# A change to a kernel

A Trainium2 kernel in raw Bass. Each change is traced through the code before it is run; then its result is given, and at the end why.

## The inputs

From the reference program:

~~~python
kernel_name = 'mk_recurrent_d1_jaxref_r8_f4af7a'
~~~

The reference program's inputs, by name, type and shape:

~~~text
L0_attn_x: float32 [4, 256, 512]
L0_attn_wq: float32 [512, 4096]
L0_attn_wk: float32 [512, 1024]
L0_attn_wv: float32 [512, 1024]
L0_attn_wo: float32 [4096, 512]
L0_ffn_w1: int32 [5504, 64]
L0_ffn_s1: float32 [11008]
L0_ffn_w2: int32 [5504, 64]
L0_ffn_s2: float32 [11008]
L0_ffn_w3: int32 [5504, 64]
L0_ffn_s3: float32 [11008]
~~~

## The kernel

This version passes the check below. Parts that the changes do not touch are left out, as marked.

~~~python
from contextlib import ExitStack
import numpy as np
import concourse.bass as bass
from concourse import mybir
B, SEQ, D = 4, 256, 512
HD, NQ, NKV = 128, 32, 8
GH = NQ // NKV
HALF = HD // 2
F = 1376
GROUP = 64
P = 128
TOK = B * SEQ
NT = TOK // P
DT = D // P
IT = 512
FT = -(-F // P)
FR = F - (FT - 1) * P
PK = DT * P
FP = FT * P
EPS = 1e-5
SM = float(HD) ** -0.5
NEG = -3.0e38
TOP = 3.0e38
RING = 5
CHUNKS = 6 + GH
ALL_W = CHUNKS * NKV
ALL_Y = NT * NKV
C_COS, C_SIN, C_MASK, C_ID, C_W = 0, SEQ, 2 * SEQ, 2 * SEQ + 3 * P, 2 * SEQ + 4 * P
def build(nc, x, wq, wk, wv, wo, w13, s13, w2, s2, const, shifts, out):
    f32, f32r, i32 = mybir.dt.float32, mybir.dt.float32r, mybir.dt.int32
    ALU, ACT = mybir.AluOpType, mybir.ActivationFunctionType
# ... lines 32 to 37 left out
    with ctx:
        def sb(name, shape, dt, at=ctx):
            return at.enter_context(nc.sbuf_tensor(name, shape, dt))
        def sem(name):
            return ctx.enter_context(nc.semaphore(name))
        gate = sb("gate", [P, NT, D], f32)
        cst = sb("cst", [P, C_W], f32)
        cos, sin = cst[:, C_COS:C_COS + SEQ], cst[:, C_SIN:C_SIN + SEQ]
        mask, ident = cst[:, C_MASK:C_MASK + 3 * P], cst[:, C_ID:C_ID + P]
        raw = sb("raw", [P, RING, D], f32)
        xh = sb("xh", [P, DT, TOK], f32r)
        xl = sb("xl", [P, DT, TOK], f32r)
        main = ctx.enter_context(ExitStack())
        ffn = ctx.enter_context(ExitStack())
        W13h = sb("W13h", [P, 2, 2, DT, P], f32r, ffn)
        W13l = sb("W13l", [P, 2, 2, DT, P], f32r, ffn)
        pk = sb("pk", [P, 2, 2, PK], i32, ffn)
        sc = sb("sc", [P, 2, 2, PK], f32, ffn)
        nib = sb("nib", [P, 2, PK], i32, ffn)
        W13 = sb("W13", [P, 2, PK], f32, ffn)
        act_h = sb("act_h", [P, 2, IT], f32, ffn)
        pk2 = sb("pk2", [P, 2, D], i32, ffn)
        sc2 = sb("sc2", [P, 2, D], f32, ffn)
        nib2 = sb("nib2", [P, D], i32, ffn)
        W2 = sb("W2", [P, 2, D], f32, ffn)
        shc = sb("shc", [P, 4], i32, ffn)
        stat = sb("stat", [P, NT, 6], f32, ffn)
        mv = sb("mv", [P, NT, 2], f32, ffn)
        std = sb("std", [P, 4, NT], f32, ffn)
        early = ffn.enter_context(ExitStack())
        xn = sb("xn", [P, NT, D], f32, early)
        early.close()
# ... lines 70 to 98 left out
        bank = [ctx.enter_context(nc.psum_tensor(f"bank{i}", [P, 512], f32)) for i in range(8)]
        S_B, PJ_B, T_B, O_B = bank[0:2], bank[2:4], bank[4:6], bank[6:8]
        X_B = (0, 1, 6, 7, 0, 1, 6, 7)
        F_B = (7, 6, 1, 0)
        const_in, id_in, shift_in, out_done = sem("const_in"), sem("id_in"), sem("shift_in"), sem("out_done")
        x_in = [sem(f"x_in{i}") for i in range(NT)]
        w13_in = [[sem(f"w13_in{i}{m}") for m in range(2)] for i in range(2)]
        w2_in = [sem(f"w2_in{i}") for i in range(2)]
        raw_in = [sem(f"raw_in{i}") for i in range(RING)]
        stats_done, mv_done, ln_small, std_done = (
            sem("stats_done"), sem("mv_done"), sem("ln_small"), sem("std_done"))
        xn_done, xT_ps, xh_done, xl_done = sem("xn_done"), sem("xT_ps"), sem("xh_done"), sem("xl_done")
        nib_done, W13_done, W13h_done, W13l_first, W13l_done = (
            sem("nib_done"), sem("W13_done"), sem("W13h_done"), sem("W13l_first"), sem("W13l_done"))
        nib2_done, W2_done, W2h_done, W2l_done = (
            sem("nib2_done"), sem("W2_done"), sem("W2h_done"), sem("W2l_done"))
        ab_ps, silu_done, h_done, hh_done, hl_done = (
            sem("ab_ps"), sem("silu_done"), sem("h_done"), sem("hh_done"), sem("hl_done"))
        ffn_ps, ffn_read, gate_done = sem("ffn_ps"), sem("ffn_read"), sem("gate_done")
        scores_ps, masked, exp_done, rinv_done, probs_done = (
            sem("scores_ps"), sem("masked"), sem("exp_done"), sem("rinv_done"), sem("probs_done"))
        proj_ps, cos_done, swapped, sin_done, rope_done = (
            sem("proj_ps"), sem("cos_done"), sem("swapped"), sem("sin_done"), sem("rope_done"))
# ... lines 122 to 129 left out
        def wait(eng, s, value):
            if isinstance(value, int) and value <= 0:
                return
            eng.wait_ge(s, value)
        def cnt(per, g, bp, c):
            return 2 * per * g + (per * bp + c)
        def turn(t, half):
            return 2 * half + t if t < 2 else 2 * t + half
        def second(ap):
            return ap.rearrange("p (b t n) -> p b t n", b=2, t=2)[:, :, 1, :]
        def spread(ap, *sizes):
            return ap.to_broadcast(list(sizes))
        block = ctx.enter_context(nc.Block())
        def wo_chunk(g, h):
            return CHUNKS * g + (6 + h)
        def in_chunk(g, c):
            return CHUNKS * g + c
        @block.sync
        def _(sp):
            def load_x(i):
                sp.dma_start(xn[:, i, :], x_v[:, i, :]).then_inc(x_in[i], 16)
            def load13(t, m):
                wait(sp, W13_done, 2 * t + m - 3)
                s = t % 2
                for half in range(2):
                    rows = slice(half * HALF, half * HALF + HALF)
                    sp.dma_start(pk[rows, s, m, :], w13[:, t, m, :]).then_inc(w13_in[s][m], 16)
                    sp.dma_start(sc[rows, s, m, :], s13[half, t, m:m + 1, :].to_broadcast([HALF, PK])) \
                        .then_inc(w13_in[s][m], 16)
            def load2(t):
                wait(sp, W2_done, t - 1)
                sp.dma_start(pk2[:, t % 2, :], w2[t]).then_inc(w2_in[t % 2], 16)
                sp.dma_start(sc2[:, t % 2, :], s2[t]).then_inc(w2_in[t % 2], 16)
            for i in range(4):
                load_x(i)
            sp.dma_start(ident, const[:, C_ID:C_ID + P]).then_inc(id_in, 16)
            for i in range(4, NT):
                load_x(i)
            for m in range(2):
                load13(1, m)
            sp.dma_start(shc[:, :], shifts).then_inc(shift_in, 16)
            load2(0)
            for m in range(2):
                load13(2, m)
            load2(1)
            sp.dma_start(cst[:, 0:C_ID], const[:, 0:C_ID]).then_inc(const_in, 16)
            for t in range(3, FT):
                for m in range(2):
                    load13(t, m)
                load2(t - 1)
            load2(FT - 1)
            def load_in(w, g, c):
                src = (wk_v, wv_v)[c][:, :, bass.ds(g * HD, HD)] if c < 2 else \
                    wq_v[:, :, bass.ds(g * (GH * HD) + (c - 2) * HD, HD)]
                s = w if isinstance(w, int) else c + CHUNKS
                sp.dma_start(raw[:, s % RING, :].rearrange("p (t n) -> p t n", t=DT), src) \
                    .then_inc(raw_in[s % RING], 16)
            for c in range(6):
                wait(sp, wl_done, c - RING + 1)
                load_in(c, 0, c)
            def group_loads(g, last):
                for h in range(GH):
                    wait(sp, wl_done, wo_chunk(g, h) - RING + 1)
                    sp.dma_start(raw[:, (6 + h) % RING, :], wo[bass.ds(g * (GH * HD) + h * HD, HD), :]) \
                        .then_inc(raw_in[(6 + h) % RING], 16)
                if not last:
                    for c in range(6):
                        wait(sp, wl_done, in_chunk(g + 1, c) - RING + 1)
                        load_in(None, g + 1, c)
# ... lines 199 to 217 left out
        def _(pool):
            def w13_first(t, m):
                pool.wait_ge(W13h_done, 2 * t + m + 1)
                nc.gpsimd.tensor_tensor(W13l[:, t, m].rearrange("p t n -> p (t n)"), W13[:, m, :],
                                        W13h[:, t, m].rearrange("p t n -> p (t n)").bitcast(f32),
                                        ALU.subtract).then_inc(W13l_first, 1)
            def hid_lo(t, half):
                n = turn(t, half)
                pool.wait_ge(hh_done, n + 1)
                cols = slice(half * IT, half * IT + IT)
                nc.gpsimd.tensor_tensor(hl[:, t % 4, cols], act_h[:, n % 2, :], hh[:, t % 4, cols].bitcast(f32),
                                        ALU.subtract).then_inc(hl_done, 1)
            def w2_lo(t):
                pool.wait_ge(W2h_done, t + 1)
                nc.gpsimd.tensor_tensor(W2l[:, t, :], W2[:, t % 2, :], W2h[:, t, :].bitcast(f32),
                                        ALU.subtract).then_inc(W2l_done, 1)
            for t in range(2):
                for m in range(2):
                    w13_first(t, m)
            hid_lo(0, 0)
            hid_lo(1, 0)
            hid_lo(0, 1)
            w2_lo(0)
            hid_lo(1, 1)
            w2_lo(1)
            for t in range(2, FT - 1):
                hid_lo(t, 0)
                w2_lo(t)
                hid_lo(t, 1)
            w2_lo(FT - 1)
            def w_lo(w, slot, hi, lo):
                pool.wait_ge(wh_done, w + 1)
                nc.gpsimd.tensor_tensor(lo, raw[:, slot, :], hi.bitcast(f32), ALU.subtract).then_inc(wl_done, 1)
            def flat(ap):
                return ap.rearrange("p t n -> p (t n)")
            def lo_in(g, c):
                w_lo(in_chunk(g, c), c % RING, flat(wih[:, c]), flat(wil[:, c]))
            def lo_wo(g, h):
                w_lo(wo_chunk(g, h), (6 + h) % RING, woh[:, h, :], wol[:, h, :])
            def sin_part(g, bp, c):
                s = (5 * bp + c) % 2
                pool.wait_ge(swapped, cnt(5, g, bp, c + 1))
                v = swap[:, s, :].rearrange("p (b n) -> p b n", b=2)
                nc.gpsimd.tensor_tensor(v, v, spread(sin.unsqueeze(1), P, 2, SEQ), ALU.mult).then_inc(sin_done, 1)
                pool.wait_ge(sin_done, cnt(5, g, bp, c + 1))
                pool.wait_ge(cos_done, cnt(5, g, bp, c + 1))
                dst = q[:, c - 1, :] if c else k[:, bp, :]
                nc.gpsimd.tensor_tensor(dst, dst, swap[:, s, :], ALU.add).then_inc(rope_done, 1)
            pool.wait_ge(ab_ps, 4 * FT)
            for c in range(6):
                lo_in(0, c)
            hid_lo(10, 0)
            hid_lo(10, 1)
            pool.wait_ge(const_in, 16)
            for c in range(5):
                sin_part(0, 0, c)
            def rest(t):
                pool.wait_ge(acc_done, 8 * (NKV - 2) + t + 1)
                pool.wait_ge(gate_done, NT)
                nc.gpsimd.tensor_tensor(acc[:, t, :], acc[:, t, :], gate[:, t, :], ALU.mult).then_inc(rest_mul, 1)
                w = ALL_W + t
                pool.wait_ge(rest_mul, t + 1)
                pool.wait_ge(raw_in[w % RING], 16 * (w // RING + 1))
                nc.gpsimd.tensor_tensor(acc[:, t, :], acc[:, t, :], raw[:, w % RING, :], ALU.add) \
                    .then_inc(rest_done, 1)
            def add_rest(t):
                pool.wait_ge(acc_done, 8 * (NKV - 1) + t + 1)
                nc.gpsimd.tensor_tensor(gate[:, t, :], gate[:, t, :], acc[:, t, :], ALU.add).then_inc(final, 1)
            def step(g, bp, last):
                ng, nbp = (g, 1) if bp == 0 else (g + 1, 0)
                more = not (last and bp == 1)
# ... lines 289 to 308 left out
                if nxt:
                    for c in range(6):
                        lo_in(g + 1, c)
            def group(g, last=False):
                step(g, 0, last)
                step(g, 1, last)
            group(0)
            with pool.Fori(1, NKV - 1) as g:
                group(g)
            group(NKV - 1, True)
        @block.scalar
        def _(act):
            def load13_first(m):
                for half in range(2):
                    rows = slice(half * HALF, half * HALF + HALF)
                    act.dma_start(pk[rows, 0, m, :], w13[:, 0, m, :]).then_inc(w13_in[0][m], 16)
                    act.dma_start(sc[rows, 0, m, :], s13[half, 0, m:m + 1, :].to_broadcast([HALF, PK])) \
                        .then_inc(w13_in[0][m], 16)
            def root(part):
                act.wait_ge(ln_small, 5 * part + 1)
                cols = slice(4 * part, 4 * part + 4)
                nc.scalar.activation(std[:, 1, cols], std[:, 0, cols], ACT.Sqrt).then_inc(std_done, 1)
            def x_hi(i):
                act.wait_ge(xT_ps, i + 1)
                nc.scalar.activation(xh[:, :, i * P:(i + 1) * P],
                                     bank[X_B[i]][:, :].rearrange("p (t n) -> p t n", t=DT),
                                     ACT.Copy).then_inc(xh_done, 1)
            def w13_hi(t, m):
                act.wait_ge(W13_done, 2 * t + m + 1)
                if t > 1:
                    act.wait_ge(ab_ps, 2 * turn(t - 2, 1) + 2)
                nc.scalar.activation(W13h[:, t % 2, m].rearrange("p t n -> p (t n)"), W13[:, m, :],
                                     ACT.Copy).then_inc(W13h_done, 1)
            def silu(t, half):
                n = turn(t, half)
                act.wait_ge(ab_ps, 2 * n + 1)
                wait(act, hl_done, n - 1)
                nc.scalar.activation(act_h[:, n % 2, :], bank[2 + 2 * (n % 2)][:, :], ACT.Silu).then_inc(silu_done, 1)
            def hid_hi(t, half):
                n = turn(t, half)
                act.wait_ge(h_done, n + 1)
                wait(act, ffn_ps, NT * (t // 2 - 1))
                nc.scalar.activation(hh[:, t % 4, half * IT:half * IT + IT], act_h[:, n % 2, :],
                                     ACT.Copy).then_inc(hh_done, 1)
            def w2_hi(t):
                act.wait_ge(W2_done, t + 1)
                nc.scalar.activation(W2h[:, t, :], W2[:, t % 2, :], ACT.Copy).then_inc(W2h_done, 1)
            load13_first(0)
            load13_first(1)
            w13_hi(0, 0)
            root(0)
            for i in range(4):
                x_hi(i)
            w13_hi(0, 1)
            w13_hi(1, 0)
            w13_hi(1, 1)
            root(1)
            silu(0, 0)
            for i in range(4, NT):
                x_hi(i)
            hid_hi(0, 0)
            silu(1, 0)
            hid_hi(1, 0)
            silu(0, 1)
            hid_hi(0, 1)
            w13_hi(2, 0)
            w13_hi(2, 1)
            w2_hi(0)
            silu(1, 1)
            hid_hi(1, 1)
            w13_hi(3, 0)
            w13_hi(3, 1)
            w2_hi(1)
            for t in range(2, FT - 1):
                silu(t, 0)
                hid_hi(t, 0)
                silu(t, 1)
                hid_hi(t, 1)
                if t + 2 < FT:
                    w13_hi(t + 2, 0)
                    w13_hi(t + 2, 1)
                w2_hi(t)
            silu(10, 0)
            silu(10, 1)
            w2_hi(10)
            def w_hi(slot, use, hi):
                act.wait_ge(raw_in[slot], 16 * use)
                nc.scalar.activation(hi, raw[:, slot, :], ACT.Copy).then_inc(wh_done, 1)
            def hi_in(g, c):
                wait(act, proj_ps, cnt(6, g, -1, c + 1))
                w_hi(c % RING, 2 * g + (c // RING + 1), wih[:, c].rearrange("p t n -> p (t n)"))
            def hi_wo(g, h):
                wait(act, y_ps, 8 * g)
                w_hi((6 + h) % RING, 2 * g + ((6 + h) // RING + 1), woh[:, h, :])
            def halves(g, bp, c):
                a = 5 * bp + c
                act.wait_ge(proj_ps, cnt(6, g, bp, (c + 2 if c else 1)))
                wait(act, rope_done, cnt(5, g, bp, c - 1))
                src = PJ_B[(c + 1 if c else 0) % 2]
                nc.scalar.activation(swap[0:HALF, a % 2, :], src[HALF:P, :], ACT.Copy)
                nc.scalar.activation(swap[HALF:P, a % 2, :], src[0:HALF, :], ACT.Copy).then_inc(swapped, 1)
            def kq_hi(g, bp, c):
                act.wait_ge(rope_done, cnt(5, g, bp, c + 1))
                if c:
                    nc.scalar.activation(qh[:, c - 1], second(q[:, c - 1]), ACT.Copy).then_inc(khq_done, 1)
                else:
                    wait(act, scores_ps, cnt(8, g, bp, -8))
                    nc.scalar.activation(kh[:, bp, :], k[:, bp, :], ACT.Copy).then_inc(khq_done, 1)
            def v_out(g, bp):
                act.wait_ge(proj_ps, cnt(6, g, bp, 2))
                wait(act, v_ps, cnt(1, g, bp, 0))
                nc.scalar.activation(vT[:, :], PJ_B[1][:, :], ACT.Copy).then_inc(vT_done, 1)
            def v_hi(g, bp, t_bank):
                act.wait_ge(v_ps, cnt(1, g, bp, 1))
                wait(act, o_ps, cnt(4, g, bp, -4))
                nc.scalar.activation(vh[:, bp].rearrange("p t n -> p (t n)"), t_bank[:, :],
                                     ACT.Copy).then_inc(vh_done, 1)
            def exps(g, bp, b, h):
                s = 4 * b + h
                act.wait_ge(masked, cnt(8, g, bp, s + 1))
                for i, (c0, c1) in enumerate(((0, P), (P, 3 * P))):
                    e = nc.scalar.activation(probs[:, s, c0:c1], probs[:, s, c0:c1], ACT.Exp,
                                             bias=nmx[:, s, i:i + 1], scale=-1.0, accum_out=rsum[:, s, i:i + 1])
                e.then_inc(exp_done, 1)
            def p_hi(g, bp, b, r):
                j = 4 * b + r
                act.wait_ge(pT_ps, cnt(6, g, bp, 3 * b + r + 1))
                wait(act, o_ps, cnt(4, g, bp, 2 * b))
                nc.scalar.activation(ph[:, r, :], T_B[(7 * bp + j) % 2][:, :], ACT.Copy).then_inc(ph_done, 1)
            def o_hi(g, bp, j):
                act.wait_ge(o_ps, cnt(4, g, bp, j + 1))
                wait(act, y_ps, cnt(4, g, bp, j - 3))
                nc.scalar.activation(oh[:, j].rearrange("p h n -> p (h n)"), O_B[j % 2][:, :],
                                     ACT.Copy).then_inc(oh_done, 1)
            act.wait_ge(ab_ps, 4 * FT)
            for c in range(6):
                hi_in(0, c)
            hid_hi(10, 0)
            hid_hi(10, 1)
            halves(0, 0, 0)
            v_out(0, 0)
            for t in range(NT):
                act.wait_ge(ffn_read, 5 * NT + t + 1)
                nc.scalar.activation(gate[:, t, :], gate[:, t, :], ACT.Silu).then_inc(gate_done, 1)
            halves(0, 0, 1)
# ... lines 454 to 459 left out
            for h in range(GH):
                exps(0, 0, 0, h)
            def step(g, bp, last):
                ng, nbp = (g, 1) if bp == 0 else (g + 1, 0)
                more = not (last and bp == 1)
# ... lines 465 to 516 left out
                if nxt:
                    for c in range(6):
                        hi_in(g + 1, c)
            def group(g, last=False):
                step(g, 0, last)
                step(g, 1, last)
# ... lines 523 to 526 left out
        @block.vector
        def _(dve):
            def stats(i):
                dve.wait_ge(x_in[i], 16)
                nc.vector.bn_stats(stat[:, i, :], xn[:, i, :]).then_inc(stats_done, 1)
            def scales(part):
                tiles = range(4 * part, 4 * part + 4)
                for i in tiles:
                    dve.wait_ge(stats_done, i + 1)
                    nc.vector.bn_aggr(mv[:, i, :], stat[:, i, :]).then_inc(mv_done, 1)
                dve.wait_ge(mv_done, tiles[-1] + 1)
                v, r0, r, t = [std[:, n, 4 * part:4 * part + 4] for n in (0, 1, 2, 3)]
                nc.vector.tensor_scalar(v, mv[:, tiles[0]:tiles[-1] + 1, 1], EPS, None, ALU.add) \
                    .then_inc(ln_small, 1)
                dve.wait_ge(std_done, part + 1)
                nc.vector.reciprocal(r, r0).then_inc(ln_small, 1)
                dve.wait_ge(ln_small, 5 * part + 2)
                nc.vector.tensor_tensor(t, r, r, ALU.mult).then_inc(ln_small, 1)
                dve.wait_ge(ln_small, 5 * part + 3)
                nc.vector.scalar_tensor_tensor(out=r0, in0=t, scalar=-0.5, in1=v, op0=ALU.mult,
                                               op1=ALU.mult).then_inc(ln_small, 1)
                dve.wait_ge(ln_small, 5 * part + 4)
                nc.vector.scalar_tensor_tensor(out=t, in0=r0, scalar=1.5, in1=r, op0=ALU.add,
                                               op1=ALU.mult).then_inc(ln_small, 1)
                dve.wait_ge(ln_small, 5 * part + 5)
            def norm(i):
                nc.vector.tensor_scalar(xn[:, i, :], xn[:, i, :], mv[:, i, 0:1], std[:, 3, i:i + 1],
                                        ALU.subtract, ALU.mult).then_inc(xn_done, 1)
            def x_lo(i):
                dve.wait_ge(xh_done, i + 1)
                cols = slice(i * P, (i + 1) * P)
                nc.vector.tensor_tensor(xl[:, :, cols], bank[X_B[i]][:, :].rearrange("p (t n) -> p t n", t=DT),
                                        xh[:, :, cols].bitcast(f32), ALU.subtract).then_inc(xl_done, 1)
            def dequant13(t, m):
                s = t % 2
                dve.wait_ge(w13_in[s][m], 64 * (t // 2 + 1))
                if 1 <= t <= 2:
                    dve.wait_ge(W13l_first, 2 * t + m - 1)
                wait(dve, W13_done, 2 * t + m)
                nc.vector.tensor_scalar(nib[0:HALF, m, :], pk[0:HALF, s, m, :], 4, None, ALU.arith_shift_right)
                nc.vector.tensor_scalar(nib[HALF:P, m, :], pk[HALF:P, s, m, :], 28, 28, ALU.logical_shift_left,
                                        ALU.arith_shift_right).then_inc(nib_done, 1)
                dve.wait_ge(nib_done, 2 * t + m + 1)
                nc.vector.tensor_tensor(W13[:, m, :], nib[:, m, :], sc[:, s, m, :], ALU.mult).then_inc(W13_done, 1)
            def w13_lo(t, m):
                dve.wait_ge(W13h_done, 2 * t + m + 1)
                nc.vector.tensor_tensor(W13l[:, t % 2, m].rearrange("p t n -> p (t n)"), W13[:, m, :],
                                        W13h[:, t % 2, m].rearrange("p t n -> p (t n)").bitcast(f32),
                                        ALU.subtract).then_inc(W13l_done, 1)
            def hid(t, half):
                n = turn(t, half)
                dve.wait_ge(silu_done, n + 1)
                dve.wait_ge(ab_ps, 2 * n + 2)
                nc.vector.tensor_tensor(act_h[:, n % 2, :], act_h[:, n % 2, :], bank[3 + 2 * (n % 2)][:, :],
                                        ALU.mult).then_inc(h_done, 1)
            def dequant2(t):
                s = t % 2
                dve.wait_ge(w2_in[s], 32 * (t // 2 + 1))
                wait(dve, W2_done, t)
                nc.vector.tensor_tensor(nib2[:, :].rearrange("p (e j) -> p e j", j=4),
                                        pk2[:, s, :].rearrange("p (e j) -> p e j", j=4),
                                        spread(shc[:, :].unsqueeze(1), P, P, 4), ALU.logical_shift_left) \
                    .then_inc(nib2_done, 1)
                dve.wait_ge(nib2_done, 2 * t + 1)
                nc.vector.tensor_scalar(nib2[:, :], nib2[:, :], 28, None, ALU.arith_shift_right) \
                    .then_inc(nib2_done, 1)
                dve.wait_ge(nib2_done, 2 * t + 2)
                wait(dve, W2l_done, t - 1)
                nc.vector.tensor_tensor(W2[:, s, :], nib2[:, :], sc2[:, s, :], ALU.mult).then_inc(W2_done, 1)
            def ffn_add(u):
                for i in range(NT):
                    dve.wait_ge(ffn_ps, 8 * u + (i + 1))
                    src = bank[F_B[i % 4]][:, :]
                    if u == 0:
                        nc.vector.tensor_copy(gate[:, i, :], src).then_inc(ffn_read, 1)
                    else:
                        dve.wait_ge(ffn_read, 8 * u + (i - 7))
                        nc.vector.tensor_tensor(gate[:, i, :], gate[:, i, :], src, ALU.add).then_inc(ffn_read, 1)
            stats(0)
            stats(1)
            stats(2)
            dequant13(0, 0)
            stats(3)
            scales(0)
            for i in range(4):
                norm(i)
            for i in range(4):
                x_lo(i)
            dequant13(0, 1)
            dequant13(1, 0)
            stats(4)
            stats(5)
            dequant13(1, 1)
            stats(6)
            stats(7)
            scales(1)
            for i in range(4, NT):
                norm(i)
            hid(0, 0)
            for i in range(4, NT):
                x_lo(i)
            dequant13(2, 0)
            dequant13(2, 1)
            dve.wait_ge(shift_in, 16)
            dequant2(0)
            hid(1, 0)
            hid(0, 1)
            w13_lo(2, 0)
            w13_lo(2, 1)
            dequant13(3, 0)
            dequant13(3, 1)
            dequant2(1)
            hid(1, 1)
            w13_lo(3, 0)
            w13_lo(3, 1)
            for t in range(2, FT):
                if t + 2 < FT:
                    dequant13(t + 2, 0)
                hid(t, 0)
                if t + 2 < FT:
                    dequant13(t + 2, 1)
                dequant2(t)
                hid(t, 1)
                if t + 2 < FT:
                    w13_lo(t + 2, 0)
                    w13_lo(t + 2, 1)
                if t % 2 == 0:
                    ffn_add(t // 2 - 1)
            def cos_part(g, bp, c):
                dve.wait_ge(swapped, cnt(5, g, bp, c + 1))
                if c == 0:
                    wait(dve, scores_ps, cnt(8, g, bp, -8))
                dst = q[:, c - 1, :] if c else k[:, bp, :]
                nc.vector.tensor_tensor(dst.rearrange("p (b n) -> p b n", b=2),
                                        PJ_B[(c + 1 if c else 0) % 2][:, :].rearrange("p (b n) -> p b n", b=2),
                                        spread(cos.unsqueeze(1), P, 2, SEQ), ALU.mult).then_inc(cos_done, 1)
            def kq_lo(g, bp, c):
                dve.wait_ge(khq_done, cnt(5, g, bp, c + 1))
                if c:
                    nc.vector.tensor_tensor(ql[:, c - 1], second(q[:, c - 1]), qh[:, c - 1].bitcast(f32),
                                            ALU.subtract).then_inc(klq_done, 1)
                else:
                    nc.vector.tensor_tensor(kl[:, bp, :], k[:, bp, :], kh[:, bp, :].bitcast(f32),
                                            ALU.subtract).then_inc(klq_done, 1)
            def masking(g, bp, b, h0):
                wait(dve, pT_ps, cnt(6, g, bp, 3 * b - 3))
# ... lines 673 to 681 left out
            def normalise(g, bp, b, h):
                s = 4 * b + h
                dve.wait_ge(exp_done, cnt(8, g, bp, s + 1))
                nc.vector.reciprocal(rinv[:, s, :], rsum[:, s, :]).then_inc(rinv_done, 1)
                dve.wait_ge(rinv_done, cnt(8, g, bp, s + 1))
                for i, (c0, c1) in enumerate(((0, P), (P, 3 * P))):
                    m = nc.vector.tensor_scalar(probs[:, s, c0:c1], probs[:, s, c0:c1], rinv[:, s, i:i + 1], None,
                                                ALU.mult)
                m.then_inc(probs_done, 1)
            def p_lo(g, bp, b, r):
                dve.wait_ge(ph_done, cnt(6, g, bp, 3 * b + r + 1))
                nc.vector.tensor_tensor(pl[:, r, :], T_B[(7 * bp + 4 * b + r) % 2][:, :], ph[:, r, :].bitcast(f32),
                                        ALU.subtract).then_inc(pl_done, 1)
            def v_lo(g, bp, t_bank):
                dve.wait_ge(vh_done, cnt(1, g, bp, 1))
                nc.vector.tensor_tensor(vl[:, bp].rearrange("p t n -> p (t n)"), t_bank[:, :],
                                        vh[:, bp].rearrange("p t n -> p (t n)").bitcast(f32),
                                        ALU.subtract).then_inc(vl_done, 1)
            def o_lo(g, bp, j):
                dve.wait_ge(oh_done, cnt(4, g, bp, j + 1))
                nc.vector.tensor_tensor(ol[:, j].rearrange("p h n -> p (h n)"), O_B[j % 2][:, :],
                                        oh[:, j].rearrange("p h n -> p (h n)").bitcast(f32),
                                        ALU.subtract).then_inc(ol_done, 1)
            def accumulate(g, bp, t):
                dve.wait_ge(y_ps, cnt(4, g, bp, t + 1))
                wait(dve, acc_done, cnt(4, g, bp, t - 7))
                a, o = acc[:, 4 * bp + t, :], O_B[t % 2][:, :]
                if isinstance(g, int) and g == 0:
                    nc.vector.tensor_copy(a, o).then_inc(acc_done, 1)
                else:
                    nc.vector.tensor_tensor(a, a, o, ALU.add).then_inc(acc_done, 1)
# ... lines 713 to 811 left out
            def group(g, last=False):
                step(g, 0, last)
                step(g, 1, last)
# ... lines 815 to 819 left out
        def _(pe):
            def three(out_, pairs, ahead=None):
                n = len(pairs)
                for i, (sh, sl, mh, ml) in enumerate(pairs):
                    if ahead and i in ahead:
                        ahead[i]()
                    nc.tensor.matmul(out_, sh, mh, start=(i == 0), stop=False)
                    nc.tensor.matmul(out_, sh, ml, start=False, stop=False)
                    m = nc.tensor.matmul(out_, sl, mh, start=False, stop=(i == n - 1))
                return m
            pe.wait_ge(id_in, 16)
            def x_turn(i):
                pe.wait_ge(xn_done, i + 1)
                wait(pe, xl_done, i - 3)
                for d in range(DT):
                    m = nc.tensor.transpose(bank[X_B[i]][:, d * P:(d + 1) * P], xn[:, i, d * P:(d + 1) * P], ident)
                m.then_inc(xT_ps, 1)
            def w13_mult(t, half, m, ahead=None):
                n, s = turn(t, half), t % 2
                wait(pe, h_done, n - 1)
                if t < 2:
                    pe.wait_ge(xl_done, 4 * half + 4)
                    pe.wait_ge(W13l_first, 2 * t + m + 1)
                else:
                    pe.wait_ge(W13l_done, 2 * t + m - 3)
                cols = slice(half * IT, half * IT + IT)
                three(bank[2 + 2 * (n % 2) + m][:, :],
                      [(W13h[:, s, m, d, :], W13l[:, s, m, d, :], xh[:, d, cols], xl[:, d, cols])
                       for d in range(DT)], ahead).then_inc(ab_ps, 1)
            def w13_tile(t):
                for half in range(2):
                    for m in range(2):
                        w13_mult(t, half, m)
            def w2_mult(u, pair):
                pe.wait_ge(W2l_done, min(2 * u + 2, FT))
                pe.wait_ge(hl_done, 4 * u + 2 * len(pair))
                for i in range(NT):
                    wait(pe, ffn_read, 8 * u + (i - 3))
                    cols = slice(i * P, (i + 1) * P)
                    three(bank[F_B[i % 4]][:, :],
                          [(hh[:, (2 * u + e) % 4, cols], hl[:, (2 * u + e) % 4, cols], W2h[:, 2 * u + e, :],
                            W2l[:, 2 * u + e, :]) for e in pair]).then_inc(ffn_ps, 1)
            for i in range(4):
                x_turn(i)
            w13_mult(0, 0, 0)
            w13_mult(0, 0, 1)
            w13_mult(1, 0, 0)
            x_turn(4)
            x_turn(5)
            w13_mult(1, 0, 1, {2: lambda: x_turn(6), 3: lambda: x_turn(7)})
            for t in range(2):
                w13_mult(t, 1, 0)
                w13_mult(t, 1, 1)
            w13_tile(2)
            w2_mult(0, (0, 1))
            for u in range(1, FT // 2):
                w13_tile(2 * u + 1)
                w13_tile(2 * u + 2)
                w2_mult(u, (0, 1))
            def project(g, bp, c, ahead=None):
                if bp == 0:
                    pe.wait_ge(wl_done, in_chunk(g, c) + 1)
                if c == 3:
                    wait(pe, vT_done, cnt(1, g, bp, 1))
                else:
                    r = {0: -1, 1: 0, 2: 1, 4: 2, 5: 3}[c]
                    wait(pe, cos_done, cnt(5, g, bp, r))
                cols = slice(bp * IT, bp * IT + IT)
                three(PJ_B[c % 2][:, :],
                      [(wih[:, c, d, :], wil[:, c, d, :], xh[:, d, cols], xl[:, d, cols])
                       for d in range(DT)], ahead).then_inc(proj_ps, 1)
            def v_turn(g, bp, t_bank):
                pe.wait_ge(vT_done, cnt(1, g, bp, 1))
                for t in range(IT // P):
                    i = nc.tensor.transpose(t_bank[:, t * P:(t + 1) * P], vT[:, t * P:(t + 1) * P], ident)
                i.then_inc(v_ps, 1)
# ... lines 896 to 937 left out
            def out_project(g, bp, t, early=False):
                pe.wait_ge(ol_done, cnt(4, g, bp, t + 1 if t > 1 or early else t + 3))
                if t > 1:
                    pe.wait_ge(acc_done, cnt(4, g, bp, t - 1))
                if bp == 0 and t == 0:
                    pe.wait_ge(wl_done, wo_chunk(g, GH - 1) + 1)
                three(O_B[t % 2][:, :], [(oh[:, t, h, :], ol[:, t, h, :], woh[:, h, :], wol[:, h, :])
                                         for h in range(GH)]).then_inc(y_ps, 1)
# ... lines 946 to 1017 left out
            def group(g, last=False):
                step(g, 0, last)
                step(g, 1, last)
# ... lines 1021 to 1046 left out
def laid2(w, s):
    flat = np.arange(D)[None, :] * F + np.arange(F)[:, None]
    wt, st = np.zeros((FP, D), np.int32), np.zeros((FP, D), np.float32)
    wt[:F] = w[flat // P, flat % GROUP]
    st[:F] = s[flat // GROUP]
    return wt.reshape(FT, P, D), st.reshape(FT, P, D)
def shift_counts():
    first = (np.arange(4)[None, :] * F + np.arange(P)[:, None]) % P < GROUP
    return np.where(first, 24, 28).astype(np.int32)
def kernel(**inputs):
    import numpy as _np
    import concourse.bacc as _bacc
    from concourse import mybir as _mybir
    from concourse.bass_utils import run_bass_kernel_spmd as _run
    nc = _bacc.Bacc("TRN2", target_bir_lowering=False, num_devices=1)
    own = {n: _np.asarray(a) for n, a in inputs.items()}
    w13, s13 = laid13((own["L0_ffn_w1"], own["L0_ffn_w3"]), (own["L0_ffn_s1"], own["L0_ffn_s3"]))
    w2, s2 = laid2(own["L0_ffn_w2"], own["L0_ffn_s2"])
    arrays, args = {}, []
    for name, a in [(n, own["L0_attn_" + n]) for n in ("x", "wq", "wk", "wv", "wo")] + [
            ("w13", w13), ("s13", s13), ("w2", w2), ("s2", s2), ("constants", constants()),
            ("shifts", shift_counts())]:
        a = _np.ascontiguousarray(a)
        arrays[f"in_{name}"] = a
        args.append(nc.dram_tensor(f"in_{name}", a.shape, _mybir.dt.from_np(a.dtype), kind="ExternalInput").ap())
    args.append(nc.dram_tensor("out_0", (B, SEQ, D), _mybir.dt.float32, kind="ExternalOutput").ap())
    build(nc, *args)
    r = _run(nc, [arrays], core_ids=[0])
    return r.results[0]["out_0"]
~~~

## The check

Each version is built for the chip and then run in the instruction-level simulator with its race detector on. The run must end, and the outputs must be finite and agree with the reference within bounds. A version can fail by a data race, a semaphore race, a deadlock, NaN or inf, wrong values, a read of memory that it has not written, or a refusal by the build. The simulator fills memory that was never written with NaN and refuses most reads of bytes that still belong to an earlier tile.

## Change 1, to the kernel above

~~~diff
--- before.py
+++ after.py
@@ -60,7 +60,8 @@
         sc2 = sb("sc2", [P, 2, D], f32, ffn)
         nib2 = sb("nib2", [P, D], i32, ffn)
         W2 = sb("W2", [P, 2, D], f32, ffn)
-        shc = sb("shc", [P, 4], i32, ffn)
+        shc = sb("shc", [P, 6], i32, ffn)
+        warm = sb("warm", [P, 2], f32, ffn)
         stat = sb("stat", [P, NT, 6], f32, ffn)
         mv = sb("mv", [P, NT, 2], f32, ffn)
         std = sb("std", [P, 4, NT], f32, ffn)
@@ -112,6 +113,7 @@
             sem("nib_done"), sem("W13_done"), sem("W13h_done"), sem("W13l_first"), sem("W13l_done"))
         nib2_done, W2_done, W2h_done, W2l_done = (
             sem("nib2_done"), sem("W2_done"), sem("W2h_done"), sem("W2l_done"))
+        warm_set = sem("warm_set")
         ab_ps, silu_done, h_done, hh_done, hl_done = (
             sem("ab_ps"), sem("silu_done"), sem("h_done"), sem("hh_done"), sem("hl_done"))
         ffn_ps, ffn_read, gate_done = sem("ffn_ps"), sem("ffn_read"), sem("gate_done")
@@ -133,6 +135,9 @@
             eng.wait_ge(s, value)
         def cnt(per, g, bp, c):
             return 2 * per * g + (per * bp + c)
+        PARTS = ((0, 1), (2, 3), (4, 5, 6, 7))
+        def part_of(i):
+            return [i in tiles for tiles in PARTS].index(True)
         def turn(t, half):
             return 2 * half + t if t < 2 else 2 * t + half
         def second(ap):
@@ -160,23 +165,23 @@
                 wait(sp, W2_done, t - 1)
                 sp.dma_start(pk2[:, t % 2, :], w2[t]).then_inc(w2_in[t % 2], 16)
                 sp.dma_start(sc2[:, t % 2, :], s2[t]).then_inc(w2_in[t % 2], 16)
-            for i in range(4):
-                load_x(i)
-            sp.dma_start(ident, const[:, C_ID:C_ID + P]).then_inc(id_in, 16)
+            load_x(0)
+            load_x(1)
+            load13(0, 0)
+            load_x(2)
+            load_x(3)
+            load13(0, 1)
+            load13(1, 0)
             for i in range(4, NT):
                 load_x(i)
-            for m in range(2):
-                load13(1, m)
-            sp.dma_start(shc[:, :], shifts).then_inc(shift_in, 16)
-            load2(0)
-            for m in range(2):
-                load13(2, m)
-            load2(1)
-            sp.dma_start(cst[:, 0:C_ID], const[:, 0:C_ID]).then_inc(const_in, 16)
-            for t in range(3, FT):
+            load13(1, 1)
+            for t in range(2, FT):
                 for m in range(2):
                     load13(t, m)
-                load2(t - 1)
+                if t == 2:
+                    sp.dma_start(cst[:, 0:C_ID], const[:, 0:C_ID]).then_inc(const_in, 16)
+                load2(t - 2)
+            load2(FT - 2)
             load2(FT - 1)
             def load_in(w, g, c):
                 src = (wk_v, wv_v)[c][:, :, bass.ds(g * HD, HD)] if c < 2 else \
@@ -237,14 +242,16 @@
             hid_lo(0, 0)
             hid_lo(1, 0)
             hid_lo(0, 1)
-            w2_lo(0)
             hid_lo(1, 1)
-            w2_lo(1)
             for t in range(2, FT - 1):
                 hid_lo(t, 0)
-                w2_lo(t)
+                w2_lo(t - 2)
                 hid_lo(t, 1)
+            w2_lo(FT - 3)
+            hid_lo(FT - 1, 0)
+            w2_lo(FT - 2)
             w2_lo(FT - 1)
+            hid_lo(FT - 1, 1)
             def w_lo(w, slot, hi, lo):
                 pool.wait_ge(wh_done, w + 1)
                 nc.gpsimd.tensor_tensor(lo, raw[:, slot, :], hi.bitcast(f32), ALU.subtract).then_inc(wl_done, 1)
@@ -266,8 +273,6 @@
             pool.wait_ge(ab_ps, 4 * FT)
             for c in range(6):
                 lo_in(0, c)
-            hid_lo(10, 0)
-            hid_lo(10, 1)
             pool.wait_ge(const_in, 16)
             for c in range(5):
                 sin_part(0, 0, c)
@@ -318,16 +323,14 @@
             group(NKV - 1, True)
         @block.scalar
         def _(act):
-            def load13_first(m):
-                for half in range(2):
-                    rows = slice(half * HALF, half * HALF + HALF)
-                    act.dma_start(pk[rows, 0, m, :], w13[:, 0, m, :]).then_inc(w13_in[0][m], 16)
-                    act.dma_start(sc[rows, 0, m, :], s13[half, 0, m:m + 1, :].to_broadcast([HALF, PK])) \
-                        .then_inc(w13_in[0][m], 16)
             def root(part):
-                act.wait_ge(ln_small, 5 * part + 1)
-                cols = slice(4 * part, 4 * part + 4)
+                act.wait_ge(ln_small, 6 * part + 1)
+                cols = slice(PARTS[part][0], PARTS[part][-1] + 1)
                 nc.scalar.activation(std[:, 1, cols], std[:, 0, cols], ACT.Sqrt).then_inc(std_done, 1)
+            def norm(i):
+                act.wait_ge(ln_small, 6 * part_of(i) + 6)
+                nc.scalar.activation(xn[:, i, :], xn[:, i, :], ACT.Identity, bias=std[:, 0, i:i + 1],
+                                     scale=std[:, 3, i:i + 1]).then_inc(xn_done, 1)
             def x_hi(i):
                 act.wait_ge(xT_ps, i + 1)
                 nc.scalar.activation(xh[:, :, i * P:(i + 1) * P],
@@ -353,19 +356,30 @@
             def w2_hi(t):
                 act.wait_ge(W2_done, t + 1)
                 nc.scalar.activation(W2h[:, t, :], W2[:, t % 2, :], ACT.Copy).then_inc(W2h_done, 1)
-            load13_first(0)
-            load13_first(1)
+            act.dma_start(ident, const[:, C_ID:C_ID + P]).then_inc(id_in, 16)
+            act.dma_start(shc[:, :], shifts).then_inc(shift_in, 16)
+            act.wait_ge(warm_set, 1)
+            nc.scalar.activation(warm[:, 1:2], warm[:, 0:1], ACT.Sqrt)
+            root(0)
+            norm(0)
+            norm(1)
             w13_hi(0, 0)
-            root(0)
-            for i in range(4):
-                x_hi(i)
+            x_hi(0)
+            x_hi(1)
+            root(1)
+            norm(2)
+            norm(3)
             w13_hi(0, 1)
+            x_hi(2)
+            x_hi(3)
             w13_hi(1, 0)
             w13_hi(1, 1)
-            root(1)
-            silu(0, 0)
+            root(2)
+            for i in range(4, NT):
+                norm(i)
             for i in range(4, NT):
                 x_hi(i)
+            silu(0, 0)
             hid_hi(0, 0)
             silu(1, 0)
             hid_hi(1, 0)
@@ -373,24 +387,26 @@
             hid_hi(0, 1)
             w13_hi(2, 0)
             w13_hi(2, 1)
-            w2_hi(0)
             silu(1, 1)
             hid_hi(1, 1)
             w13_hi(3, 0)
             w13_hi(3, 1)
-            w2_hi(1)
             for t in range(2, FT - 1):
                 silu(t, 0)
                 hid_hi(t, 0)
+                w2_hi(t - 2)
                 silu(t, 1)
                 hid_hi(t, 1)
                 if t + 2 < FT:
                     w13_hi(t + 2, 0)
                     w13_hi(t + 2, 1)
-                w2_hi(t)
+            w2_hi(FT - 3)
             silu(10, 0)
+            hid_hi(10, 0)
+            w2_hi(FT - 2)
+            w2_hi(FT - 1)
             silu(10, 1)
-            w2_hi(10)
+            hid_hi(10, 1)
             def w_hi(slot, use, hi):
                 act.wait_ge(raw_in[slot], 16 * use)
                 nc.scalar.activation(hi, raw[:, slot, :], ACT.Copy).then_inc(wh_done, 1)
@@ -443,8 +459,6 @@
             act.wait_ge(ab_ps, 4 * FT)
             for c in range(6):
                 hi_in(0, c)
-            hid_hi(10, 0)
-            hid_hi(10, 1)
             halves(0, 0, 0)
             v_out(0, 0)
             for t in range(NT):
@@ -530,28 +544,27 @@
                 dve.wait_ge(x_in[i], 16)
                 nc.vector.bn_stats(stat[:, i, :], xn[:, i, :]).then_inc(stats_done, 1)
             def scales(part):
-                tiles = range(4 * part, 4 * part + 4)
+                tiles = PARTS[part]
+                first, last = tiles[0], tiles[-1] + 1
                 for i in tiles:
                     dve.wait_ge(stats_done, i + 1)
                     nc.vector.bn_aggr(mv[:, i, :], stat[:, i, :]).then_inc(mv_done, 1)
-                dve.wait_ge(mv_done, tiles[-1] + 1)
-                v, r0, r, t = [std[:, n, 4 * part:4 * part + 4] for n in (0, 1, 2, 3)]
-                nc.vector.tensor_scalar(v, mv[:, tiles[0]:tiles[-1] + 1, 1], EPS, None, ALU.add) \
-                    .then_inc(ln_small, 1)
+                dve.wait_ge(mv_done, last)
+                v, r0, r, t = [std[:, n, first:last] for n in (0, 1, 2, 3)]
+                nc.vector.tensor_scalar(v, mv[:, first:last, 1], EPS, None, ALU.add).then_inc(ln_small, 1)
                 dve.wait_ge(std_done, part + 1)
                 nc.vector.reciprocal(r, r0).then_inc(ln_small, 1)
-                dve.wait_ge(ln_small, 5 * part + 2)
+                dve.wait_ge(ln_small, 6 * part + 2)
                 nc.vector.tensor_tensor(t, r, r, ALU.mult).then_inc(ln_small, 1)
-                dve.wait_ge(ln_small, 5 * part + 3)
+                dve.wait_ge(ln_small, 6 * part + 3)
                 nc.vector.scalar_tensor_tensor(out=r0, in0=t, scalar=-0.5, in1=v, op0=ALU.mult,
                                                op1=ALU.mult).then_inc(ln_small, 1)
-                dve.wait_ge(ln_small, 5 * part + 4)
+                dve.wait_ge(ln_small, 6 * part + 4)
                 nc.vector.scalar_tensor_tensor(out=t, in0=r0, scalar=1.5, in1=r, op0=ALU.add,
                                                op1=ALU.mult).then_inc(ln_small, 1)
-                dve.wait_ge(ln_small, 5 * part + 5)
-            def norm(i):
-                nc.vector.tensor_scalar(xn[:, i, :], xn[:, i, :], mv[:, i, 0:1], std[:, 3, i:i + 1],
-                                        ALU.subtract, ALU.mult).then_inc(xn_done, 1)
+                dve.wait_ge(ln_small, 6 * part + 5)
+                nc.vector.scalar_tensor_tensor(out=v, in0=mv[:, first:last, 0], scalar=-1.0, in1=t, op0=ALU.mult,
+                                               op1=ALU.mult).then_inc(ln_small, 1)
             def x_lo(i):
                 dve.wait_ge(xh_done, i + 1)
                 cols = slice(i * P, (i + 1) * P)
@@ -563,9 +576,8 @@
                 if 1 <= t <= 2:
                     dve.wait_ge(W13l_first, 2 * t + m - 1)
                 wait(dve, W13_done, 2 * t + m)
-                nc.vector.tensor_scalar(nib[0:HALF, m, :], pk[0:HALF, s, m, :], 4, None, ALU.arith_shift_right)
-                nc.vector.tensor_scalar(nib[HALF:P, m, :], pk[HALF:P, s, m, :], 28, 28, ALU.logical_shift_left,
-                                        ALU.arith_shift_right).then_inc(nib_done, 1)
+                nc.vector.tensor_scalar(nib[:, m, :], pk[:, s, m, :], shc[:, 4:5], shc[:, 5:6],
+                                        ALU.logical_shift_left, ALU.arith_shift_right).then_inc(nib_done, 1)
                 dve.wait_ge(nib_done, 2 * t + m + 1)
                 nc.vector.tensor_tensor(W13[:, m, :], nib[:, m, :], sc[:, s, m, :], ALU.mult).then_inc(W13_done, 1)
             def w13_lo(t, m):
@@ -585,7 +597,7 @@
                 wait(dve, W2_done, t)
                 nc.vector.tensor_tensor(nib2[:, :].rearrange("p (e j) -> p e j", j=4),
                                         pk2[:, s, :].rearrange("p (e j) -> p e j", j=4),
-                                        spread(shc[:, :].unsqueeze(1), P, P, 4), ALU.logical_shift_left) \
+                                        spread(shc[:, 0:4].unsqueeze(1), P, P, 4), ALU.logical_shift_left) \
                     .then_inc(nib2_done, 1)
                 dve.wait_ge(nib2_done, 2 * t + 1)
                 nc.vector.tensor_scalar(nib2[:, :], nib2[:, :], 28, None, ALU.arith_shift_right) \
@@ -602,56 +614,56 @@
                     else:
                         dve.wait_ge(ffn_read, 8 * u + (i - 7))
                         nc.vector.tensor_tensor(gate[:, i, :], gate[:, i, :], src, ALU.add).then_inc(ffn_read, 1)
+            nc.vector.memset(warm[:, :], 1.0).then_inc(warm_set, 1)
             stats(0)
             stats(1)
+            scales(0)
+            dve.wait_ge(shift_in, 16)
+            dequant13(0, 0)
             stats(2)
-            dequant13(0, 0)
+            x_lo(0)
+            x_lo(1)
             stats(3)
-            scales(0)
-            for i in range(4):
-                norm(i)
-            for i in range(4):
-                x_lo(i)
+            scales(1)
             dequant13(0, 1)
+            x_lo(2)
+            x_lo(3)
             dequant13(1, 0)
-            stats(4)
-            stats(5)
+            for i in range(4, NT):
+                stats(i)
+            scales(2)
             dequant13(1, 1)
-            stats(6)
-            stats(7)
-            scales(1)
-            for i in range(4, NT):
-                norm(i)
-            hid(0, 0)
             for i in range(4, NT):
                 x_lo(i)
+            hid(0, 0)
             dequant13(2, 0)
+            hid(1, 0)
             dequant13(2, 1)
-            dve.wait_ge(shift_in, 16)
-            dequant2(0)
-            hid(1, 0)
             hid(0, 1)
             w13_lo(2, 0)
             w13_lo(2, 1)
             dequant13(3, 0)
             dequant13(3, 1)
-            dequant2(1)
             hid(1, 1)
             w13_lo(3, 0)
             w13_lo(3, 1)
             for t in range(2, FT):
                 if t + 2 < FT:
                     dequant13(t + 2, 0)
+                    dequant13(t + 2, 1)
                 hid(t, 0)
-                if t + 2 < FT:
-                    dequant13(t + 2, 1)
-                dequant2(t)
+                dequant2(t - 2)
+                if t == FT - 1:
+                    dequant2(t - 1)
+                    dequant2(t)
                 hid(t, 1)
                 if t + 2 < FT:
                     w13_lo(t + 2, 0)
                     w13_lo(t + 2, 1)
-                if t % 2 == 0:
-                    ffn_add(t // 2 - 1)
+                if t > 2 and t % 2:
+                    ffn_add((t - 3) // 2)
+            ffn_add(FT // 2 - 1)
+            ffn_add(FT // 2)
             def cos_part(g, bp, c):
                 dve.wait_ge(swapped, cnt(5, g, bp, c + 1))
                 if c == 0:
@@ -846,12 +858,21 @@
                 three(bank[2 + 2 * (n % 2) + m][:, :],
                       [(W13h[:, s, m, d, :], W13l[:, s, m, d, :], xh[:, d, cols], xl[:, d, cols])
                        for d in range(DT)], ahead).then_inc(ab_ps, 1)
+            def w13_start(m, part):
+                cols = slice(2 * part * P, (2 * part + 2) * P)
+                pe.wait_ge(W13l_first, m + 1)
+                pe.wait_ge(xl_done, 2 * part + 2)
+                i = three(bank[2 + m][:, cols],
+                          [(W13h[:, 0, m, d, :], W13l[:, 0, m, d, :], xh[:, d, cols], xl[:, d, cols])
+                           for d in range(DT)])
+                if part:
+                    i.then_inc(ab_ps, 1)
             def w13_tile(t):
                 for half in range(2):
                     for m in range(2):
                         w13_mult(t, half, m)
             def w2_mult(u, pair):
-                pe.wait_ge(W2l_done, min(2 * u + 2, FT))
+                pe.wait_ge(W2l_done, 2 * u + len(pair))
                 pe.wait_ge(hl_done, 4 * u + 2 * len(pair))
                 for i in range(NT):
                     wait(pe, ffn_read, 8 * u + (i - 3))
@@ -859,23 +880,26 @@
                     three(bank[F_B[i % 4]][:, :],
                           [(hh[:, (2 * u + e) % 4, cols], hl[:, (2 * u + e) % 4, cols], W2h[:, 2 * u + e, :],
                             W2l[:, 2 * u + e, :]) for e in pair]).then_inc(ffn_ps, 1)
-            for i in range(4):
-                x_turn(i)
-            w13_mult(0, 0, 0)
-            w13_mult(0, 0, 1)
-            w13_mult(1, 0, 0)
-            x_turn(4)
+            x_turn(0)
+            x_turn(1)
+            w13_start(0, 0)
+            x_turn(2)
+            x_turn(3)
+            w13_start(0, 1)
+            w13_start(1, 0)
+            w13_start(1, 1)
+            w13_mult(1, 0, 0, {3: lambda: x_turn(4)})
             x_turn(5)
             w13_mult(1, 0, 1, {2: lambda: x_turn(6), 3: lambda: x_turn(7)})
             for t in range(2):
                 w13_mult(t, 1, 0)
                 w13_mult(t, 1, 1)
             w13_tile(2)
-            w2_mult(0, (0, 1))
-            for u in range(1, FT // 2):
-                w13_tile(2 * u + 1)
-                w13_tile(2 * u + 2)
+            for u in range(FT // 2 - 1):
+                w13_tile(2 * u + 3)
                 w2_mult(u, (0, 1))
+                w13_tile(2 * u + 4)
+            w2_mult(FT // 2 - 1, (0, 1))
             def project(g, bp, c, ahead=None):
                 if bp == 0:
                     pe.wait_ge(wl_done, in_chunk(g, c) + 1)
@@ -1052,7 +1076,8 @@
     return wt.reshape(FT, P, D), st.reshape(FT, P, D)
 def shift_counts():
     first = (np.arange(4)[None, :] * F + np.arange(P)[:, None]) % P < GROUP
-    return np.where(first, 24, 28).astype(np.int32)
+    half = np.concatenate([np.where(np.arange(P)[:, None] < HALF, 24, 28), np.full((P, 1), 28)], axis=1)
+    return np.concatenate([np.where(first, 24, 28), half], axis=1).astype(np.int32)
 def kernel(**inputs):
     import numpy as _np
     import concourse.bacc as _bacc
~~~

### Trace

1. The hunks, in order.
- SBUF: `shc` widens to 6 columns; a `warm` [P, 2] f32 tile is added.
- Semaphore `warm_set` is added; `PARTS` and `part_of` split the 8 token tiles into groups of 2, 2 and 4.
- SP: `load13(0, m)` moves here from ACT; the order of `load_x`, `load13`, `load2` and the `cst` load changes; `ident` and `shc` loads leave.
- Pool: `w2_lo` is delayed by two tiles; `hid_lo(10, *)` moves earlier.
- ACT: `root` uses three parts and a stride of 6 on `ln_small`; `norm` moves here; the startup order, `w2_hi` and `hid_hi(10, *)` change.
- DVE: `scales` has six `ln_small` increments a part; the shift in `dequant13` is one instruction with pointer shifts; the startup, `dequant2` and `ffn_add` orders change.
- PE: `w13_start` splits the first tile into two column parts of banks 2 and 3; `w2_mult` and the start order change.
- Host: `shift_counts` returns [P, 6].

2. Space: `shc` grows by 8 bytes a partition and `warm` adds 8, so the sum need not be formed. `memset(warm)` on DVE increments `warm_set`; ACT waits for 1 before it reads `warm[:, 0:1]`. Column 1 is written once and never read. This closes.

3. Are the shift operands legal and equal in value? `shc[:, 4:5]` and `shc[:, 5:6]` are two [P, 1] operands, both int32. The Trainium skill's page on DVE scalar operands says that two pointer scalars must share a dtype and that in raw-bit mode a 4-byte pointer scalar reaches the lane as raw bits. Host rows below 64 get 24 then 28, which takes bits 4 to 7 with sign; the old `>> 4` gives the same for a sign-extended byte. How `laid13` packs is left out. Rows from 64 get 28 and 28, as before. `dve.wait_ge(shift_in, 16)` stands before `dequant13(0, 0)`, so the bytes are there.

4. `ln_small` counts in `scales(part)`: add 6p+1, reciprocal 6p+2, square 6p+3, then 6p+4, 6p+5, and the new `v` product 6p+6. `root` waits for 6p+1, `norm` for `6 * part_of(i) + 6`. For p = 0 that is 1 and 6; for p = 2, 13 and 18. The `v` product reads `t` after the wait for 6p+5. `mv_done` waits are 2, 4, 8, which match the tiles aggregated. `bn_stats` of a tile finishes before `norm` overwrites it, through `stats_done`, `mv_done` and `ln_small`. The values agree: x·t + (−mean·t).

5. First trips of the startup. DVE: memset, `stats(0)`, `stats(1)`, `scales(0)` waiting `std_done` 1. ACT: the warm activation, then `root(0)`, which waits `ln_small` 1 and supplies `std_done` 1. DVE ends `scales(0)` at `ln_small` 6; ACT runs `norm(0)`, `norm(1)`. DVE `dequant13(0, 0)` makes `W13_done` 1; ACT `w13_hi(0, 0)` needs 1. PE has `id_in` from the ACT queue and runs `x_turn(0)`, `x_turn(1)`; ACT runs `x_hi(0)`, `x_hi(1)`; DVE, after `stats(2)`, runs `x_lo(0)`, `x_lo(1)`. No cycle here.

6. Second part. DVE: `stats(3)`, `scales(1)` waiting `std_done` 2. ACT after `x_hi(1)` is at `root(1)`, which supplies it, then `norm(2)`, `norm(3)`. DVE `dequant13(0, 1)` makes `W13_done` 2, after which ACT passes `w13_hi(0, 1)`. `x_turn(2)` and `x_turn(3)` follow `w13_start(0, 0)`, which needs `W13l_first` 1 and `xl_done` 2; both exist by now. ACT then runs `x_hi(2)`, `x_hi(3)` and DVE `x_lo(2)`, `x_lo(3)`.

7. Third part: is the same order kept? ACT runs `w13_hi(1, 0)`, then `w13_hi(1, 1)`, then `root(2)`. DVE runs `dequant13(1, 0)`, `stats(4)` to `stats(7)`, `scales(2)`, then `dequant13(1, 1)`.
- `w13_hi(1, 1)` waits `act.wait_ge(W13_done, 2 * t + m + 1)`, that is 4.
- DVE's `W13_done` increments before `scales(2)` are (0,0), (0,1) and (1,0): 3. The fourth comes from `dequant13(1, 1)`.
- `scales(2)` contains `dve.wait_ge(std_done, part + 1)`, that is 3. `std_done` is incremented only in `root`, and `root(0)` and `root(1)` give 2. The third is `root(2)`, behind `w13_hi(1, 1)` on ACT.

8. Can either wait be met from elsewhere? The printed increments of `std_done` are in `root` alone and of `W13_done` in `dequant13` alone, and DVE and ACT each run their own stream in order; the Trainium skill calls both strict FIFO. ACT waits for DVE's fourth `W13_done`, DVE waits for ACT's third `std_done`. The cycle is closed on every schedule. In the version before, `dequant13(1, 1)` stood ahead of `scales(1)`, matching `w13_hi(1, 1)` ahead of `root(1)`; the new DVE order swaps the pair while ACT keeps it.

9. The others stop behind it. PE's `x_turn(4)`, now inside `w13_mult(1, 0, 0)`, needs `xn_done` 5 from `norm(4)`, which ACT has not reached; before that it also needs `W13l_first` 3. Pool's `w13_first(1, 1)` needs `W13h_done` 4. SP's `load13(3, 1)` needs `W13_done` 4.

10. Does a race come earlier? `w13_start` writes columns 0–255 and then 256–511 of bank 2. The second group's `start` clears the bank's written bits but not the data, and the first group has ended, so its sums stay; nothing accumulates on them again. `x_turn(4)` reuses bank 0 only after `xl_done` 1. `dequant13(1, 0)` waits `W13l_first` 1 before it overwrites `W13[:, 0]`. `load13(2, m)` waits `W13_done` m+1, so `w13_in[0][m]` has reached 64 before its next increments. No unordered pair is met before step 7.

11. The end of the FFN, briefly. ACT's loop to t = 9 ends with `w2_hi(7)`, then `w2_hi(FT - 3)`, which waits `W2_done` 9, ahead of `silu(10, 0)`. DVE's ninth `W2_done` is `dequant2(8)` in trip t = 10, after `hid(10, 0)`, which waits `silu_done` 21, i.e. `silu(10, 0)`. That is a second cycle of the same pair, which would be met if the first were absent.

12. The SP order for the late tiles holds: `load2(10)` waits `W2_done` 9 and `load13(t)` waits only on earlier dequants. `w2_mult` for u = 0 asks `W2l_done` 2 and `hl_done` 4, both issued earlier on Pool than the operations that depend on that result.

13. Weighing: the operand changes and counts hold up, while the ACT and DVE orders contradict each other at the third normalisation part, on every schedule and early in the run. A second such cycle waits at tile 10. The forecast is that the run stops in a deadlock with DVE in `scales(2)` and ACT in `w13_hi(1, 1)`.

Verdict before the run: it deadlocks (chance of passing: 3 in 100).

### Result

The version deadlocked.

~~~text
DeadlockException: Deadlock detected!
simulate(): machine quiescent with 34 timeline(s) still parked — deadlock:
  core 0 I-1884: parked on SemWait { wait: SyncWait { sync_type: semaphore, id: 126, ant_name: Some("std_done"), wait_mode: sem_ge_imm, wait_value: Some(3), wait_reg: None }, receive_overhead_ns: 7 }
  core 0 I-3354: parked on SemWait { wait: SyncWait { sync_type: semaphore, id: 127, ant_name: Some("xn_done"), wait_mode: sem_ge_imm, wait_value: Some(5), wait_reg: None }, receive_overhead_ns: 12 }
  core 0 I-370: parked on SemWait { wait: SyncWait { sync_type: semaphore, id: 133, ant_name: Some("W13h_done"), wait_mode: sem_ge_imm, wait_value: Some(4), wait_reg: None }, receive_overhead_ns: 35 }
[cut]
~~~

## Trying a fix

Steps 7 and 8: DVE waits `std_done` 3, Pool `W13h_done` 4, PE `xn_done` 5; ACT's line is cut. The `scales(2)` order set it off. Step 11's `w2_hi(FT - 3)` needs moving too. The old printed calls supply 40 `ffn_read`, so `ffn_add(FT // 2)` likely repeats a left-out call.

~~~diff
--- before.py
+++ after.py
@@ -401,7 +401,7 @@
                     w13_hi(t + 2, 0)
                     w13_hi(t + 2, 1)
-            w2_hi(FT - 3)
             silu(10, 0)
             hid_hi(10, 0)
+            w2_hi(FT - 3)
             w2_hi(FT - 2)
             w2_hi(FT - 1)
@@ -632,6 +632,6 @@
             for i in range(4, NT):
                 stats(i)
+            dequant13(1, 1)
             scales(2)
-            dequant13(1, 1)
             for i in range(4, NT):
                 x_lo(i)
@@ -664,5 +664,4 @@
                     ffn_add((t - 3) // 2)
             ffn_add(FT // 2 - 1)
-            ffn_add(FT // 2)
             def cos_part(g, bp, c):
                 dve.wait_ge(swapped, cnt(5, g, bp, c + 1))
~~~

`dequant13(1, 1)` needs only `W13l_first` 2 and `W13_done` 3, both supplied, so ACT reaches `root(2)`. At tile 10, `silu(10, 0)` and `hid_hi(10, 0)` now precede the wait for `W2_done` 9. The removed addition rests on counting: the passing version needed `ffn_read` 48 and printed calls gave 40. If no left-out line supplies eight, ACT deadlocks. Overlapping SBUF in left-out lines remains a smaller risk. Chance of passing: 84 in 100.

The patched version passed the check.

The pass confirms that the three edits together remove the deadlock; none was tested alone, and the patched version was not run on a chip. The patch cures the fault, but puts the third part's `scales(2)` behind `dequant13(1, 1)`; ACT's `root(2)` ahead of `w13_hi(1, 1)` was another place. Dropping `ffn_add(FT // 2)` rested on a guess at left-out lines. "needs only" is false: `dequant13(1, 1)` also waits for `w13_in[1][1]` 64.

## Why change 1 failed

The deciding rule is in the code's waits and stream order: an increment that stands behind a wait on its own engine cannot help to meet that wait. The Trainium skill's overview of the engines gives each its own instruction stream. What protected these lines before was that DVE and ACT both put the weight step ahead of the normalisation step. A chip would hang too (not run).

The trace in hindsight. Steps 7 and 8 decided it, and step 9's waits hold. Two side remarks are false, and neither bears on the verdict. Step 2 says that column 1 of `warm` is written once, but `memset(warm[:, :], 1.0)` writes it and the warm activation writes it again. Step 11 says that ACT's loop ends with `w2_hi(7)`, but `silu(9, 1)` and `hid_hi(9, 1)` follow it in that trip. The trace also did not follow the added `ffn_add(FT // 2)`, which the patched version drops; ACT still waits for `ffn_read` 41 to 48, and the line that supplies those counts is left out.

The second cycle of step 11 recounts correctly: `w2_hi(8)` wants `W2_done` 9, the trips up to t = 9 give 8, and `dequant2(8)` follows `hid(10, 0)`, which wants `silu_done` 21. It was not reached in the failing run. The patched version lacks it, since `w2_hi(FT - 3)` now follows `hid_hi(10, 0)`.

Step 3's packing rested on the left-out `laid13`; the pass shows that the outputs with the new shifts stay within the check's bounds in the simulator.

To carry over. When startup work is reordered on two engines that signal each other, list both streams side by side and check that no increment needed for an awaited count stands behind a wait of the partner that this engine can meet only after its own wait.
